# A change to a kernel

A Trainium2 kernel in raw Bass. Each change is traced through the code before it is run; then its result is given, and at the end why.

## The inputs

From the reference program:

~~~python
kernel_name = 'mk_adj_preln_d2_adj_r2_d45499'
_drawn_inputs = setup_inputs
def setup_inputs(seed: int=0):
    np.random.seed(seed)
    _w = jnp.asarray
    def _rec_inputs():
        import jax
        import jax.numpy as jnp
        _gk = jax.random.key(seed)
        x = -8.776e-05 + 1 * jax.random.normal(jax.random.fold_in(_gk, 1), (10000, 128), jnp.float32)
        _a = jax.random.bernoulli(jax.random.fold_in(_gk, 2), 0.0016, (10000, 10000))
        _a = jnp.logical_or(_a, jnp.eye(10000, dtype=bool))
        _af = _a.astype(jnp.float32)
        _af = _af * jax.random.uniform(jax.random.fold_in(_gk, 3), (10000, 10000), jnp.float32, 0.05, 1)
        adj = _af
        return (x, adj)
    x, adj = _rec_inputs()
    def _L0_gnn_setup():
        import jax, jax.numpy as jnp
        import numpy as np
        N_USER = 10000
        N_ITEM = 10000
        HID = 128
        key = jax.random.key(seed)
        k1, k2, k3, k4, k5, k6, k7 = jax.random.split(key, 7)
        scale = 1.0 / np.sqrt(HID)
        return {'user_feat': jax.random.normal(k1, (N_USER, HID), dtype=jnp.float32), 'item_feat': jax.random.normal(k2, (N_ITEM, HID), dtype=jnp.float32), 'adj': jax.random.uniform(k3, (N_USER, N_ITEM), dtype=jnp.float32), 'W_item': jax.random.uniform(k4, (HID, HID), dtype=jnp.float32, minval=-scale, maxval=scale), 'b_item': jax.random.uniform(k5, (HID,), dtype=jnp.float32, minval=-scale, maxval=scale), 'W_user': jax.random.uniform(k6, (HID, HID), dtype=jnp.float32, minval=-scale, maxval=scale), 'b_user': jax.random.uniform(k7, (HID,), dtype=jnp.float32, minval=-scale, maxval=scale)}
    _L0_gnn_all = _L0_gnn_setup()
    _L0_gnn_in = {k: v for k, v in _L0_gnn_all.items() if k in ('item_feat', 'W_item', 'b_item', 'W_user', 'b_user')}
    del _L0_gnn_all
    def _L1_gnn_setup():
        import jax, jax.numpy as jnp
        import numpy as np
        key = jax.random.key(seed)
        k1, k2, k3, k4 = jax.random.split(key, 4)
        N, F_in, F_out = (4096, 128, 128)
        x = jax.random.normal(k1, (N, F_in), dtype=jnp.float32)
        adj = jax.random.uniform(k2, (N, N), dtype=jnp.float32)
        lim = 1.0 / np.sqrt(F_in)
        W = jax.random.uniform(k3, (F_out, F_in), dtype=jnp.float32, minval=-lim, maxval=lim)
        b = jax.random.uniform(k4, (F_out,), dtype=jnp.float32, minval=-lim, maxval=lim)
        return {'x': x, 'adj': adj, 'W': W, 'b': b}
    _L1_gnn_all = _L1_gnn_setup()
    _L1_gnn_in = {k: v for k, v in _L1_gnn_all.items() if k in ('W', 'b')}
    del _L1_gnn_all
    return {'x': x, 'adj': adj, 'L0_gnn_item_feat': _L0_gnn_in['item_feat'], 'L0_gnn_W_item': _L0_gnn_in['W_item'], 'L0_gnn_b_item': _L0_gnn_in['b_item'], 'L0_gnn_W_user': _L0_gnn_in['W_user'], 'L0_gnn_b_user': _L0_gnn_in['b_user'], 'L1_gnn_W': _L1_gnn_in['W'], 'L1_gnn_b': _L1_gnn_in['b']}
def setup_inputs(seed=0):
    import zlib
    import numpy as np
    out = dict(_drawn_inputs(seed))
    spreads = {}
    factors = {}
    for name, (base, spread) in spreads.items():
        noise = np.random.default_rng([zlib.crc32(name.encode()), seed]).standard_normal(out[name].shape)
        drawn = base * np.exp(spread * noise) if base else spread * noise
        out[name] = jnp.asarray(drawn.astype(out[name].dtype))
    for name, factor in factors.items():
        out[name] = (out[name] * factor).astype(out[name].dtype)
    return out
~~~

## The kernel

This version passes the check below. Parts that the changes do not touch are left out, as marked.

~~~python
import concourse.bass as bass
from concourse import mybir
from contextlib import ExitStack
F32 = mybir.dt.float32
F32R = mybir.dt.float32r
ALU = mybir.AluOpType
ACT = mybir.ActivationFunctionType
N = 10000
F = 128
ROWS = 125
CHUNKS = 4
BLOCK = ROWS * CHUNKS
BLOCKS = N // BLOCK
GROUP = CHUNKS * BLOCK
SECTION = 4
SECTIONS = BLOCKS // SECTION
SLOTS = 4
PER_SLOT = BLOCKS // SLOTS
SPLIT = 8
NATIVE = BLOCKS - SPLIT
HALF = GROUP // 2
RING = 4
LN_EPS = 1e-5
def done(n):
    return n + 1
def stored(n):
    return 16 * (n + 1)
def loaded(n):
    return 16 * n
def wait_alone(eng, semaphore, value, passed):
    eng.wait_ge(semaphore, value)
    eng.sem_inc(passed, 1)
def is_split(g):
    return g < SPLIT
def column_blocks(section):
    known = SECTION * section
    last = [known - 1] if section else []
    natives = [g for g in list(range(known, BLOCKS)) + list(range(known - 1)) if not is_split(g)]
    splits = [g for g in list(range(known, BLOCKS)) + list(range(known)) if is_split(g)]
    natives = [g for g in natives if g not in last]
    splits = [g for g in splits if g not in last]
    return natives[:2] + spread(natives[2:], splits) + last
# ... lines 43 to 45 left out
HELD = BLOCKS - SPLIT
# ... lines 47 to 65 left out
def gnn_two_layers(nc, x, adj_t, item_t, w_item_t, b_item4, w_user_t, b_user, w_out_t, b_out4, out):
    ctx = ExitStack()
    with ctx:
        def sb(name, shape, dt=F32):
            return ctx.enter_context(nc.sbuf_tensor(name, shape, dt))
        def bank(name):
            return ctx.enter_context(nc.psum_tensor(name, [128, 512], F32))
        def sem(name):
            return ctx.enter_context(nc.semaphore(name))
        x1_dram = nc.dram_tensor("x1_dram", (BLOCKS, ROWS, CHUNKS * F), F32, kind="Internal").ap()
        part_dram = nc.dram_tensor("part_dram", (BLOCKS, F, BLOCK), F32, kind="Internal").ap()
        h_high = sb("h_high", [ROWS, SPLIT * CHUNKS * F], F32R)
        h_low = sb("h_low", [ROWS, SPLIT * CHUNKS * F], F32R)
        h_whole = sb("h_whole", [ROWS, NATIVE * CHUNKS * F])
        s_high = sb("s_high", [ROWS, SPLIT * CHUNKS * F], F32R)
        s_low = sb("s_low", [ROWS, SPLIT * CHUNKS * F], F32R)
        s_whole = sb("s_whole", [ROWS, NATIVE * CHUNKS * F])
        adj_high = [sb(f"adj_high{i}", [ROWS, HALF], F32R) for i in range(RING)]
        adj_low = [sb(f"adj_low{i}", [ROWS, HALF], F32R) for i in range(RING)]
        d_sb = sb("d_sb", [ROWS, BLOCKS * CHUNKS])
        adj_sb = [sb(f"adj{i}", [128, GROUP]) for i in range(SLOTS)]
        acc = sb("acc", [ROWS, GROUP])
        fold = sb("fold", [128, BLOCK])
        ident = sb("ident", [128, 128])
        ones_col = sb("ones_col", [128, 1])
        ones_row = sb("ones_row", [1, 128])
        minus_half = sb("minus_half", [ROWS, CHUNKS])
        wu = sb("wu", [F, F])
        wo = sb("wo", [F, F])
        bu = sb("bu", [F, 1])
        bo_all = sb("bo_all", [ROWS, CHUNKS * F])
        x_in = sb("x_in", [ROWS, CHUNKS, F])
        normed = sb("normed", [ROWS, CHUNKS, F])
        x1 = sb("x1", [ROWS, CHUNKS, F])
        turned = sb("turned", [F, BLOCK])
        r_t = sb("r_t", [F, BLOCK])
        part = sb("part", [F, BLOCK])
        w_item = fold[:, 0:F]
        item_sb = [r_t, turned]
        bi_all = x1[:, :, :].rearrange("p c f -> p (c f)")
        h_tmp = [normed[:, :, :].rearrange("p c f -> p (c f)"), x_in[:, :, :].rearrange("p c f -> p (c f)")]
        b_item_row, b_out_row = h_tmp[0][0:1, :], h_tmp[1][0:1, :]
        stats = {k: sb(f"stats_{k}", [ROWS, CHUNKS, 6]) for k in "u2"}
        mv = {k: sb(f"mv_{k}", [ROWS, CHUNKS, 2]) for k in "u2"}
        var = {k: sb(f"var_{k}", [ROWS, CHUNKS]) for k in "u2"}
        rstd = {k: sb(f"rstd_{k}", [ROWS, CHUNKS]) for k in "u2"}
        deg0 = sb("deg0", [ROWS, CHUNKS])
        deg1 = sb("deg1", [ROWS, CHUNKS])
        dpow = sb("dpow", [ROWS, CHUNKS])
        dcur = sb("dcur", [ROWS, CHUNKS])
        z1, z2, ps_u, ps_r, ps_h, ps_s, ps_d = (bank(n) for n in ("z1", "z2", "ps_u", "ps_r", "ps_h", "ps_s", "ps_d"))
        z_banks = [z1, z2]
        consts_in = sem("consts_in")
        consts_set = sem("consts_set")
        ident_zero = sem("ident_zero")
        item_in = [sem(f"item_in{i}") for i in range(2)]
        bias_mm = sem("bias_mm")
        bias_done = sem("bias_done")
        h_mm = sem("h_mm")
        h_done = sem("h_done")
        adj_in = [sem(f"adj_in{i}") for i in range(SLOTS)]
# ... lines 127 to 129 left out
        natives_used = sem("natives_used")
        row_sums = sem("row_sums")
        waits_passed = sem("waits_passed")
        STAGES = ("u_stats", "u_aggr", "u_var", "u_rstd", "u_norm", "u_turned", "u_relu", "u_added",
                  "z1_summed", "r_relu", "r_turned", "x1_made", "l2_stats", "l2_aggr", "l2_var", "l2_rstd",
                  "h2_norm", "h2_turned", "h2_relu", "sup_mm", "sup_bias", "s_scaled", "s_high", "s_made",
                  "x1s_made",
                  "fold_half", "fold_made", "deg_mm", "deg_zero", "deg_safe", "deg_pow", "d_cur", "d_made",
                  "part_made", "zt_made", "zt_turned", "out_made")
        STAGES_DMA = ("xu_in", "xr_in", "x1_stored", "part_stored", "part_in", "x1_in", "out_stored")
        S = {n: sem(n) for n in STAGES + STAGES_DMA}
        part_zero = sem("part_zero")
        h_sum = sem("h_sum")
        h_high_made = sem("h_high_made")
# ... lines 144 to 153 left out
        def before_is_split(b, section):
            return b <= SPLIT if isinstance(b, int) else section < SPLIT // SECTION
# ... lines 156 to 162 left out
        def whole_block(features, i):
            return features[:, i * CHUNKS * F:(i + 1) * CHUNKS * F]
        def second_loads(t, v, p):
            return loads_before(v) + (v + 1) * (t - SECTION * v) + p // SLOTS
        @block.sync
        def _(sp):
            for dst, src in ((w_item, w_item_t), (wu[:, :], w_user_t), (wo[:, :], w_out_t), (bu[:, :], b_user),
                             (b_item_row, b_item4), (b_out_row, b_out4)):
                sp.dma_start(dst, src).then_inc(consts_in, 16)
            def natives_up_to(section, p):
                return sum(not is_split(g) for g in column_blocks(section)[:p + 1])
            def pass1(b, section, first):
                for p, g in enumerate(column_blocks(section)):
# ... lines 176 to 181 left out
                                                       for q in range(SECTIONS))
                        if not first or natives > 0:
                            wait_alone(sp, natives_used, natives, waits_passed)
                    sp.dma_start(adj_sb[p % SLOTS][:, :], adj_t[b, g]).then_inc(adj_in[p % SLOTS], 16)
            def pass2(t, v, first, half):
                order = second_blocks(v)
                for p, g in enumerate(order):
# ... lines 189 to 207 left out
        def _(pool):
            for name in ("u_rstd", "l2_rstd", "deg_pow"):
                pool.sem_inc(S[name], 1)
            pool.memset(ident[:, :], 0.0).then_inc(ident_zero, 1)
            pool.memset(ones_col[:, :], 1.0).then_inc(consts_set, 1)
            pool.memset(ones_row[:, :], 1.0).then_inc(consts_set, 1)
            pool.memset(minus_half[:, :], -0.5).then_inc(consts_set, 1)
            pool.wait_ge(ident_zero, 1)
            pool.affine_select(out=ident[:, :], in_=ident[:, :], compare_op=ALU.not_equal, fill=1.0, base=0,
                               pattern=[[-1, 128]], channel_multiplier=1).then_inc(consts_set, 1)
            for i in range(2):
                pool.dma_start(item_sb[i][:, :], item_t[i]).then_inc(item_in[i], 16)
            with pool.Fori(2, BLOCKS - 1, 2) as i:
                for k in range(2):
                    wait_alone(pool, h_mm, i + k - 1, waits_passed)
                    pool.dma_start(item_sb[k][:, :], item_t[i + k]).then_inc(item_in[k], 16)
            pool.wait_ge(consts_set, 4)
            def power(dst, src, wait_on, signal, k):
                pool.wait_ge(S[wait_on], done(k + 1))
# ... lines 227 to 256 left out
            second_pass(pool, pass2)
        @block.scalar
        def _(act):
            for name in ("u_relu", "r_relu", "h2_relu", "part_made"):
                act.sem_inc(S[name], 1)
            for name in ("x1_stored", "out_stored"):
                act.sem_inc(S[name], 16)
            act.wait_ge(part_zero, 1)
            for b in range(SECTION):
                act.dma_start(part_dram[b], part[:, :]).then_inc(S["part_stored"], 16)
            act.wait_ge(consts_in, 96)
            with act.Fori(0, SPLIT - 1, 2) as i:
                for k in range(2):
                    act.wait_ge(h_sum, i + k + 1)
                    act.activation(h_high[:, bass.ts(i + k, CHUNKS * F)], h_tmp[k], ACT.Copy).then_inc(h_high_made, 1)
            def round_half(m, ring, p, half):
                if not isinstance(m, int) or m >= RING:
                    act.wait_ge(halves_used, m - RING + 1)
                act.activation(adj_high[ring % RING][:, :], adj_sb[p % SLOTS][0:ROWS, half * HALF:(half + 1) * HALF],
                               ACT.Copy).then_inc(highs_made, 1)
            def store_x1(e):
                act.wait_ge(S["x1s_made"], done(e + 1))
                act.dma_start(x1_dram[e], x1[:, :, :].rearrange("p c f -> p (c f)")).then_inc(S["x1_stored"], 16)
            def relu_h2(e):
                act.wait_ge(S["h2_turned"], done(e + 1))
                act.activation(turned[:, :], ps_h[:, 0:BLOCK], ACT.Relu).then_inc(S["h2_relu"], 1)
            def pass1(b, section, first):
                n = 0
                for p, g in enumerate(column_blocks(section)):
                    if p == 7:
                        act.wait_ge(S["u_turned"], done(b + 1))
                        if not first:
                            act.wait_ge(S["sup_mm"], done(b - 1))
                        act.activation(turned[:, :], ps_u[:, 0:BLOCK], ACT.Relu).then_inc(S["u_relu"], 1)
                    if p == 13 and not first:
                        act.wait_ge(S["u_added"], done(b + 1))
                        relu_h2(b - 1)
                    if p == BLOCKS - 1 and not first:
                        store_x1(b - 1)
                    if is_split(g):
                        act.wait_ge(adj_in[p % SLOTS], 16 * (PER_SLOT * b + p // SLOTS + 1))
# ... lines 298 to 317 left out
                    S["out_stored"], 16)
            def pass2(t, v, first, half):
                if first:
                    relu_h2(BLOCKS - 1)
                    store_x1(BLOCKS - 1)
                    act.wait_ge(halves_used, 2 * SPLIT * BLOCKS)
                    for g in range(HELD, BLOCKS):
                        act.activation(whole_block(h_high, g - HELD), whole_block(s_whole, g - SPLIT),
# ... lines 326 to 338 left out
            act.wait_ge(S["out_stored"], stored(BLOCKS))
        @block.vector
        def _(dve):
            for name in ("u_stats", "u_aggr", "u_var", "u_norm", "x1_made", "l2_stats", "l2_aggr", "l2_var",
                         "h2_norm", "sup_bias", "s_scaled", "s_high", "s_made", "x1s_made", "fold_half",
                         "fold_made", "deg_zero", "deg_safe", "d_cur", "d_made", "zt_made", "out_made"):
                dve.sem_inc(S[name], 1)
            dve.memset(part[:, :], 0.0).then_inc(part_zero, 1)
            dve.wait_ge(bias_mm, 2)
            dve.tensor_copy(bi_all, ps_u[0:ROWS, :]).then_inc(bias_done, 1)
            dve.tensor_copy(bo_all[:, :], ps_h[0:ROWS, :]).then_inc(bias_done, 1)
            dve.wait_ge(bias_done, 2)
            def split_h(i, k, ps):
                wait_alone(dve, h_mm, i + k + 1, waits_passed)
                dve.tensor_tensor(h_tmp[k], ps[0:ROWS, :], bi_all, ALU.add).then_inc(h_sum, 1)
                at = bass.ts(i + k, CHUNKS * F)
                wait_alone(dve, h_high_made, i + k + 1, waits_passed)
                dve.tensor_tensor(h_low[:, at], h_tmp[k], h_high[:, at].bitcast(F32), ALU.subtract).then_inc(h_done, 1)
            with dve.Fori(0, SPLIT - 1, 2) as i:
                for k, ps in enumerate((ps_s, ps_r)):
                    split_h(i, k, ps)
            with dve.Fori(SPLIT, BLOCKS - 1, 2) as i:
                for k, ps in enumerate((ps_s, ps_r)):
                    wait_alone(dve, h_mm, i + k + 1, waits_passed)
                    dve.tensor_tensor(h_whole[:, bass.ts(i + k - SPLIT, CHUNKS * F)], ps[0:ROWS, :], bi_all,
                                      ALU.add).then_inc(h_done, 1)
            def ln_stats(src, key, n):
                for c in range(CHUNKS):
                    last = dve.bn_stats(stats[key][:, c, :], src[:, c, :])
                return last
            def ln_start(src, key, prefix, k):
                ln_stats(src, key, k).then_inc(S[prefix + "_stats"], 1)
                wait_alone(dve, S[prefix + "_stats"], done(k + 1), waits_passed)
                for c in range(CHUNKS):
                    last = dve.bn_aggr(mv[key][:, c, :], stats[key][:, c, :])
                last.then_inc(S[prefix + "_aggr"], 1)
                dve.wait_ge(S[prefix + "_aggr"], done(k + 1))
                dve.tensor_scalar(var[key][:, :], mv[key][:, :, 1], LN_EPS, None, ALU.add).then_inc(
                    S[prefix + "_var"], 1)
            def ln_apply(dst, src, key, prefix, k, signal):
                dve.wait_ge(S[prefix + "_rstd"], done(k + 1))
                for c in range(CHUNKS):
                    last = dve.tensor_scalar(dst[:, c, :], src[:, c, :], mv[key][:, c, 0:1], rstd[key][:, c:c + 1],
                                             ALU.subtract, ALU.mult)
                last.then_inc(S[signal], 1)
            def degrees(e):
                dve.wait_ge(S["deg_mm"], done(e + 1))
                dve.tensor_scalar(deg0[:, :], ps_d[0:ROWS, 0:CHUNKS], 1.0, 0.0, ALU.add, ALU.is_equal).then_inc(
                    S["deg_zero"], 1)
                dve.wait_ge(S["deg_zero"], done(e + 1))
                dve.scalar_tensor_tensor(out=deg1[:, :], in0=ps_d[0:ROWS, 0:CHUNKS], scalar=1.0, in1=deg0[:, :],
                                         op0=ALU.add, op1=ALU.add).then_inc(S["deg_safe"], 1)
            def scales(e):
                dve.wait_ge(S["deg_pow"], done(e + 1))
                dve.tensor_tensor(dcur[:, :], dpow[:, :], deg0[:, :], ALU.subtract).then_inc(S["d_cur"], 1)
                wait_alone(dve, S["d_cur"], done(e + 1), waits_passed)
                dve.tensor_copy(d_sb[:, bass.ts(e, CHUNKS)], dcur[:, :]).then_inc(S["d_made"], 1)
            def first_residual(e):
                dve.wait_ge(S["r_turned"], done(e + 1))
                dve.wait_ge(S["xr_in"], loaded(e + 1))
                dve.wait_ge(S["x1_stored"], stored(e))
                dve.tensor_tensor(x1[:, :, :].rearrange("p c f -> p (c f)"), ps_r[0:ROWS, :],
                                  x_in[:, :, :].rearrange("p c f -> p (c f)"), ALU.add).then_inc(S["x1_made"], 1)
                dve.wait_ge(S["x1_made"], done(e + 1))
                ln_start(x1, "2", "l2", e)
            def second_norm(e):
                ln_apply(normed, x1, "2", "l2", e, "h2_norm")
            def second_features(e, split):
                dve.wait_ge(S["sup_mm"], done(e + 1))
                dve.tensor_tensor(normed[:, :, :].rearrange("p c f -> p (c f)"), ps_s[0:ROWS, :], bo_all[:, :],
                                  ALU.add).then_inc(S["sup_bias"], 1)
                dve.wait_ge(S["sup_bias"], done(e + 1))
                for c in range(CHUNKS):
                    last = dve.tensor_scalar(normed[:, c, :], normed[:, c, :], dcur[:, c:c + 1], None, ALU.mult)
                last.then_inc(S["s_scaled"], 1)
                s_e = normed[:, :, :].rearrange("p c f -> p (c f)")
                wait_alone(dve, S["s_scaled"], done(e + 1), waits_passed)
                if split:
                    at = bass.ts(e, CHUNKS * F)
                    dve.tensor_copy(s_high[:, at], s_e).then_inc(S["s_high"], 1)
                    wait_alone(dve, S["s_high"], done(e + 1), waits_passed)
                    dve.tensor_tensor(s_low[:, at], s_e, s_high[:, at].bitcast(F32), ALU.subtract).then_inc(
                        S["s_made"], 1)
                else:
                    dve.tensor_copy(s_whole[:, bass.ts(e - SPLIT, CHUNKS * F)], s_e).then_inc(S["s_made"], 1)
                for c in range(CHUNKS):
                    last = dve.scalar_tensor_tensor(out=x1[:, c, :], in0=normed[:, c, :], scalar=dcur[:, c:c + 1],
                                                    in1=x1[:, c, :], op0=ALU.mult, op1=ALU.add)
                last.then_inc(S["x1s_made"], 1)
            def take_low(m, ring, p, half):
                if not isinstance(m, int) or m >= RING:
                    dve.wait_ge(halves_used, m - RING + 1)
# ... lines 431 to 433 left out
            def pass1(b, section, first):
                n = 0
                for p, g in enumerate(column_blocks(section)):
                    if p == 2:
                        dve.wait_ge(S["xu_in"], loaded(b + 1))
                        ln_start(x_in, "u", "u", b)
                    if p == 3:
                        dve.wait_ge(S["u_turned"], done(b))
                        ln_apply(normed, x_in, "u", "u", b, "u_norm")
                    if not first:
                        if p == 5:
                            degrees(b - 1)
                        if p == 8:
                            first_residual(b - 1)
                        if p == 9:
                            scales(b - 1)
                        if p == 10:
                            dve.wait_ge(S["u_turned"], done(b + 1))
                            second_norm(b - 1)
                        if p == 17:
                            second_features(b - 1, before_is_split(b, section))
                    if is_split(g):
                        for half in range(2):
                            take_low(2 * SPLIT * b + n, n, p, half)
                            n += 1
                    dve.wait_ge(adj_in[p % SLOTS], 16 * (PER_SLOT * b + p // SLOTS + 1))
                    if p == 1:
                        if not first:
                            dve.wait_ge(S["fold_made"], done(b))
                        dve.tensor_tensor(acc[:, :], adj_sb[0][0:ROWS, :], adj_sb[1][0:ROWS, :], ALU.add).then_inc(
                            row_sums, 2)
                    if p > 1:
                        dve.wait_ge(row_sums, BLOCKS * b + p)
                        dve.tensor_tensor(acc[:, :], acc[:, :], adj_sb[p % SLOTS][0:ROWS, :], ALU.add).then_inc(
                            row_sums, 1)
                dve.wait_ge(row_sums, BLOCKS * (b + 1))
                dve.tensor_tensor(acc[:, 0:HALF], acc[:, 0:HALF], acc[:, HALF:], ALU.add).then_inc(S["fold_half"], 1)
                dve.wait_ge(S["fold_half"], done(b + 1))
                dve.wait_ge(S["deg_mm"], done(b))
                dve.tensor_tensor(fold[0:ROWS, :], acc[:, 0:BLOCK], acc[:, BLOCK:HALF], ALU.add).then_inc(
                    S["fold_made"], 1)
            def take_sum(t, v, half):
                dve.wait_ge(halves_used, halves_before(t, v))
# ... lines 477 to 492 left out
            def pass2(t, v, first, half):
                if first:
                    degrees(BLOCKS - 1)
                    first_residual(BLOCKS - 1)
                    scales(BLOCKS - 1)
                    second_norm(BLOCKS - 1)
                    second_features(BLOCKS - 1, False)
                    for g in range(HELD, BLOCKS):
                        dve.wait_ge(held_high, g - HELD + 1)
# ... lines 502 to 518 left out
        def _(pe):
            for name in ("u_turned", "u_added", "z1_summed", "r_turned", "h2_turned", "sup_mm", "deg_mm",
                         "zt_turned"):
                pe.sem_inc(S[name], 1)
            pe.wait_ge(consts_in, 96)
            pe.wait_ge(consts_set, 4)
            for ps, row in ((ps_u, b_item_row), (ps_h, b_out_row)):
                pe.matmul(ps[0:ROWS, :], ones_row[:, 0:ROWS], row, start=True, stop=True).then_inc(bias_mm, 1)
            def item_block(i, k, ps):
                for c in range(CHUNKS):
                    last = pe.matmul(ps[0:ROWS, c * F:(c + 1) * F], item_sb[k][:, c * ROWS:(c + 1) * ROWS], w_item,
                                     start=True, stop=True)
                last.then_inc(h_mm, 1)
            for k, ps in enumerate((ps_s, ps_r)):
                pe.wait_ge(item_in[k], 16)
                item_block(k, k, ps)
            with pe.Fori(2, BLOCKS - 1, 2) as i:
                for k, ps in enumerate((ps_s, ps_r)):
                    pe.wait_ge(h_done, i + k - 1)
                    pe.wait_ge(item_in[k], 8 * i + 16)
                    item_block(i + k, k, ps)
            pe.wait_ge(h_done, BLOCKS)
            def tile(features, i, c):
                at = (i * CHUNKS + c) * F
                return features[:, at:at + F]
# ... lines 544 to 559 left out
            def turn_rows(ps, src, signal):
                for c in range(CHUNKS):
                    last = pe.transpose(ps[:, c * ROWS:(c + 1) * ROWS], src[:, c, :], ident[0:ROWS, 0:ROWS])
                last.then_inc(S[signal], 1)
# ... lines 564 to 581 left out
                turn_rows(ps_h, normed, "h2_turned")
            def support(e):
                pe.wait_ge(S["h2_relu"], done(e + 1))
                pe.wait_ge(S["s_made"], done(e))
                for c in range(CHUNKS):
                    last = pe.matmul(ps_s[0:ROWS, c * F:(c + 1) * F], turned[:, c * ROWS:(c + 1) * ROWS], wo[:, :],
                                     start=True, stop=True)
                last.then_inc(S["sup_mm"], 1)
            def pass1(b, section, first):
# ... lines 591 to 596 left out
                for p, g in enumerate(order):
# ... lines 598 to 618 left out
                        if g < known:
                            last = native_products(z2, s_whole, g - SPLIT, p, p == both[0], ends)
                        last.then_inc(natives_used, 1)
                    if p == 4:
                        pe.wait_ge(S["u_norm"], done(b + 1))
                        pe.wait_ge(S["u_relu"], done(b))
                        turn_rows(ps_u, normed, "u_turned")
                    if p == 8:
                        pe.wait_ge(S["u_relu"], done(b + 1))
                        pe.matmul(z1[:, 0:BLOCK], wu[:, :], turned[:, :], start=False, stop=False).then_inc(
                            S["u_added"], 1)
                    if not first:
                        if p == 1:
                            degree_sums(b - 1)
                        if p == 5:
                            turn_r(b - 1)
                        if p == 10:
                            turn_h2(b - 1)
# ... lines 637 to 677 left out
def build(nc, shapes):
    def dram(name, shape, kind="ExternalInput"):
        return nc.dram_tensor(name, shape, F32, kind=kind).ap()
# ... lines 681 to 683 left out
def kernel(x, adj, L0_gnn_item_feat, L0_gnn_W_item, L0_gnn_b_item, L0_gnn_W_user, L0_gnn_b_user, L1_gnn_W, L1_gnn_b):
# ... lines 685 to 691 left out
    adj_t = np.zeros((BLOCKS, BLOCKS, 128, CHUNKS, BLOCK), adj.dtype)
    adj_t[:, :, :ROWS] = adj.reshape(BLOCKS, BLOCK, BLOCKS, CHUNKS, ROWS).transpose(0, 2, 4, 3, 1)
    arrays = {
        "in_x": by_chunks(np.asarray(x)),
        "in_adj_t": adj_t.reshape(BLOCKS, BLOCKS, 128, GROUP),
        "in_item_t": np.ascontiguousarray(np.asarray(L0_gnn_item_feat).reshape(BLOCKS, BLOCK, F).transpose(0, 2, 1)),
        "in_w_item_t": np.ascontiguousarray(np.asarray(L0_gnn_W_item).T),
        "in_b_item": np.tile(np.asarray(L0_gnn_b_item), CHUNKS).reshape(1, CHUNKS * F),
        "in_w_user_t": np.ascontiguousarray(np.asarray(L0_gnn_W_user).T),
        "in_b_user": np.asarray(L0_gnn_b_user).reshape(F, 1),
        "in_w_out_t": np.ascontiguousarray(np.asarray(L1_gnn_W).T),
        "in_b_out": np.tile(np.asarray(L1_gnn_b), CHUNKS).reshape(1, CHUNKS * F),
# ... lines 704 to 710 left out
~~~

## The check

Each version is built for the chip and then run in the instruction-level simulator with its race detector on. The run must end, and the outputs must be finite and agree with the reference within bounds. A version can fail by a data race, a semaphore race, a deadlock, NaN or inf, wrong values, a read of memory that it has not written, or a refusal by the build. The simulator fills memory that was never written with NaN and refuses most reads of bytes that still belong to an earlier tile.

## Change 1, to the kernel above

~~~diff
--- before.py
+++ after.py
@@ -84,11 +84,10 @@
         adj_low = [sb(f"adj_low{i}", [ROWS, HALF], F32R) for i in range(RING)]
         d_sb = sb("d_sb", [ROWS, BLOCKS * CHUNKS])
         adj_sb = [sb(f"adj{i}", [128, GROUP]) for i in range(SLOTS)]
-        acc = sb("acc", [ROWS, GROUP])
+        acc = sb("acc", [128, GROUP])
         fold = sb("fold", [128, BLOCK])
         ident = sb("ident", [128, 128])
         ones_col = sb("ones_col", [128, 1])
-        ones_row = sb("ones_row", [1, 128])
         minus_half = sb("minus_half", [ROWS, CHUNKS])
         wu = sb("wu", [F, F])
         wo = sb("wo", [F, F])
@@ -101,11 +100,13 @@
         r_t = sb("r_t", [F, BLOCK])
         part = sb("part", [F, BLOCK])
         w_item = fold[:, 0:F]
-        item_sb = [r_t, turned]
+        ones_row = fold[0:1, F:2 * F]
+        items = [adj_sb[2], adj_sb[3], acc, adj_sb[2], adj_sb[3]]
         bi_all = x1[:, :, :].rearrange("p c f -> p (c f)")
         h_tmp = [normed[:, :, :].rearrange("p c f -> p (c f)"), x_in[:, :, :].rearrange("p c f -> p (c f)")]
         b_item_row, b_out_row = h_tmp[0][0:1, :], h_tmp[1][0:1, :]
         stats = {k: sb(f"stats_{k}", [ROWS, CHUNKS, 6]) for k in "u2"}
+        shift = {k: sb(f"shift_{k}", [ROWS, CHUNKS]) for k in "u2"}
         mv = {k: sb(f"mv_{k}", [ROWS, CHUNKS, 2]) for k in "u2"}
         var = {k: sb(f"var_{k}", [ROWS, CHUNKS]) for k in "u2"}
         rstd = {k: sb(f"rstd_{k}", [ROWS, CHUNKS]) for k in "u2"}
@@ -117,8 +118,9 @@
         z_banks = [z1, z2]
         consts_in = sem("consts_in")
         consts_set = sem("consts_set")
+        w_item_in = sem("w_item_in")
         ident_zero = sem("ident_zero")
-        item_in = [sem(f"item_in{i}") for i in range(2)]
+        item_in = [sem(f"item_in{i}") for i in range(len(items))]
         bias_mm = sem("bias_mm")
         bias_done = sem("bias_done")
         h_mm = sem("h_mm")
@@ -130,8 +132,8 @@
         natives_used = sem("natives_used")
         row_sums = sem("row_sums")
         waits_passed = sem("waits_passed")
-        STAGES = ("u_stats", "u_aggr", "u_var", "u_rstd", "u_norm", "u_turned", "u_relu", "u_added",
-                  "z1_summed", "r_relu", "r_turned", "x1_made", "l2_stats", "l2_aggr", "l2_var", "l2_rstd",
+        STAGES = ("u_stats", "u_aggr", "u_var", "u_rstd", "u_shift", "u_norm", "u_turned", "u_relu", "u_added",
+                  "z1_summed", "r_relu", "r_turned", "x1_made", "l2_stats", "l2_aggr", "l2_var", "l2_rstd", "l2_shift",
                   "h2_norm", "h2_turned", "h2_relu", "sup_mm", "sup_bias", "s_scaled", "s_high", "s_made",
                   "x1s_made",
                   "fold_half", "fold_made", "deg_mm", "deg_zero", "deg_safe", "deg_pow", "d_cur", "d_made",
@@ -166,9 +168,13 @@
             return loads_before(v) + (v + 1) * (t - SECTION * v) + p // SLOTS
         @block.sync
         def _(sp):
-            for dst, src in ((w_item, w_item_t), (wu[:, :], w_user_t), (wo[:, :], w_out_t), (bu[:, :], b_user),
-                             (b_item_row, b_item4), (b_out_row, b_out4)):
+            sp.dma_start(w_item, w_item_t).then_inc(w_item_in, 16)
+            for i in range(3):
+                sp.dma_start(items[i][:, :], item_t[i]).then_inc(item_in[i], 16)
+            for dst, src in ((b_item_row, b_item4), (b_out_row, b_out4), (wu[:, :], w_user_t), (wo[:, :], w_out_t),
+                             (bu[:, :], b_user)):
                 sp.dma_start(dst, src).then_inc(consts_in, 16)
+            held_back = []
             def natives_up_to(section, p):
                 return sum(not is_split(g) for g in column_blocks(section)[:p + 1])
             def pass1(b, section, first):
@@ -182,6 +188,15 @@
                                                        for q in range(SECTIONS))
                         if not first or natives > 0:
                             wait_alone(sp, natives_used, natives, waits_passed)
+                    if first and p in (2, 3):
+                        sp.wait_ge(h_mm, SLOTS * (p - 1))
+                        sp.dma_start(items[p + 1][:, :], item_t[p + 1]).then_inc(item_in[p + 1], 16)
+                        held_back.append((p, g))
+                        if p == 3:
+                            for q, h in held_back:
+                                sp.wait_ge(h_mm, SLOTS * (q + 2))
+                                sp.dma_start(adj_sb[q][:, :], adj_t[b, h]).then_inc(adj_in[q], 16)
+                        continue
                     sp.dma_start(adj_sb[p % SLOTS][:, :], adj_t[b, g]).then_inc(adj_in[p % SLOTS], 16)
             def pass2(t, v, first, half):
                 order = second_blocks(v)
@@ -210,17 +225,11 @@
                 pool.sem_inc(S[name], 1)
             pool.memset(ident[:, :], 0.0).then_inc(ident_zero, 1)
             pool.memset(ones_col[:, :], 1.0).then_inc(consts_set, 1)
-            pool.memset(ones_row[:, :], 1.0).then_inc(consts_set, 1)
+            pool.memset(ones_row, 1.0).then_inc(consts_set, 1)
             pool.memset(minus_half[:, :], -0.5).then_inc(consts_set, 1)
             pool.wait_ge(ident_zero, 1)
             pool.affine_select(out=ident[:, :], in_=ident[:, :], compare_op=ALU.not_equal, fill=1.0, base=0,
                                pattern=[[-1, 128]], channel_multiplier=1).then_inc(consts_set, 1)
-            for i in range(2):
-                pool.dma_start(item_sb[i][:, :], item_t[i]).then_inc(item_in[i], 16)
-            with pool.Fori(2, BLOCKS - 1, 2) as i:
-                for k in range(2):
-                    wait_alone(pool, h_mm, i + k - 1, waits_passed)
-                    pool.dma_start(item_sb[k][:, :], item_t[i + k]).then_inc(item_in[k], 16)
             pool.wait_ge(consts_set, 4)
             def power(dst, src, wait_on, signal, k):
                 pool.wait_ge(S[wait_on], done(k + 1))
@@ -257,18 +266,31 @@
             second_pass(pool, pass2)
         @block.scalar
         def _(act):
-            for name in ("u_relu", "r_relu", "h2_relu", "part_made"):
+            for name in ("u_relu", "r_relu", "h2_relu", "part_made", "u_norm", "h2_norm", "s_scaled", "s_high"):
                 act.sem_inc(S[name], 1)
             for name in ("x1_stored", "out_stored"):
                 act.sem_inc(S[name], 16)
             act.wait_ge(part_zero, 1)
             for b in range(SECTION):
                 act.dma_start(part_dram[b], part[:, :]).then_inc(S["part_stored"], 16)
-            act.wait_ge(consts_in, 96)
-            with act.Fori(0, SPLIT - 1, 2) as i:
-                for k in range(2):
-                    act.wait_ge(h_sum, i + k + 1)
-                    act.activation(h_high[:, bass.ts(i + k, CHUNKS * F)], h_tmp[k], ACT.Copy).then_inc(h_high_made, 1)
+            act.wait_ge(consts_in, 80)
+            for i in range(SPLIT):
+                act.wait_ge(h_sum, i + 1)
+                act.activation(whole_block(h_high, i), h_tmp[i % 2], ACT.Copy).then_inc(h_high_made, 1)
+            def apply_norm(src, key, prefix, k, signal):
+                act.wait_ge(S[prefix + "_shift"], done(k + 1))
+                for c in range(CHUNKS):
+                    last = act.activation(normed[:, c, :], src[:, c, :], ACT.Identity, bias=shift[key][:, c:c + 1],
+                                          scale=rstd[key][:, c:c + 1])
+                last.then_inc(S[signal], 1)
+            def scale_s(e, split):
+                act.wait_ge(S["sup_bias"], done(e + 1))
+                for c in range(CHUNKS):
+                    last = act.activation(normed[:, c, :], normed[:, c, :], ACT.Copy, scale=dcur[:, c:c + 1])
+                last.then_inc(S["s_scaled"], 1)
+                act.wait_ge(S["s_scaled"], done(e + 1))
+                to = s_high[:, bass.ts(e, CHUNKS * F)] if split else s_whole[:, bass.ts(e - SPLIT, CHUNKS * F)]
+                act.activation(to, normed[:, :, :].rearrange("p c f -> p (c f)"), ACT.Copy).then_inc(S["s_high"], 1)
             def round_half(m, ring, p, half):
                 if not isinstance(m, int) or m >= RING:
                     act.wait_ge(halves_used, m - RING + 1)
@@ -283,14 +305,22 @@
             def pass1(b, section, first):
                 n = 0
                 for p, g in enumerate(column_blocks(section)):
-                    if p == 7:
+                    if p == 4:
+                        if not first:
+                            act.wait_ge(S["x1s_made"], done(b - 1))
+                        apply_norm(x_in, "u", "u", b, "u_norm")
+                    if p == 8:
                         act.wait_ge(S["u_turned"], done(b + 1))
                         if not first:
                             act.wait_ge(S["sup_mm"], done(b - 1))
                         act.activation(turned[:, :], ps_u[:, 0:BLOCK], ACT.Relu).then_inc(S["u_relu"], 1)
+                    if p == 10 and not first:
+                        apply_norm(x1, "2", "l2", b - 1, "h2_norm")
                     if p == 13 and not first:
                         act.wait_ge(S["u_added"], done(b + 1))
                         relu_h2(b - 1)
+                    if p == 17 and not first:
+                        scale_s(b - 1, before_is_split(b, section))
                     if p == BLOCKS - 1 and not first:
                         store_x1(b - 1)
                     if is_split(g):
@@ -318,7 +348,9 @@
                     S["out_stored"], 16)
             def pass2(t, v, first, half):
                 if first:
+                    apply_norm(x1, "2", "l2", BLOCKS - 1, "h2_norm")
                     relu_h2(BLOCKS - 1)
+                    scale_s(BLOCKS - 1, False)
                     store_x1(BLOCKS - 1)
                     act.wait_ge(halves_used, 2 * SPLIT * BLOCKS)
                     for g in range(HELD, BLOCKS):
@@ -339,8 +371,8 @@
             act.wait_ge(S["out_stored"], stored(BLOCKS))
         @block.vector
         def _(dve):
-            for name in ("u_stats", "u_aggr", "u_var", "u_norm", "x1_made", "l2_stats", "l2_aggr", "l2_var",
-                         "h2_norm", "sup_bias", "s_scaled", "s_high", "s_made", "x1s_made", "fold_half",
+            for name in ("u_stats", "u_aggr", "u_var", "u_shift", "x1_made", "l2_stats", "l2_aggr", "l2_var",
+                         "l2_shift", "sup_bias", "s_made", "x1s_made", "fold_half",
                          "fold_made", "deg_zero", "deg_safe", "d_cur", "d_made", "zt_made", "out_made"):
                 dve.sem_inc(S[name], 1)
             dve.memset(part[:, :], 0.0).then_inc(part_zero, 1)
@@ -348,20 +380,17 @@
             dve.tensor_copy(bi_all, ps_u[0:ROWS, :]).then_inc(bias_done, 1)
             dve.tensor_copy(bo_all[:, :], ps_h[0:ROWS, :]).then_inc(bias_done, 1)
             dve.wait_ge(bias_done, 2)
-            def split_h(i, k, ps):
-                wait_alone(dve, h_mm, i + k + 1, waits_passed)
-                dve.tensor_tensor(h_tmp[k], ps[0:ROWS, :], bi_all, ALU.add).then_inc(h_sum, 1)
-                at = bass.ts(i + k, CHUNKS * F)
-                wait_alone(dve, h_high_made, i + k + 1, waits_passed)
-                dve.tensor_tensor(h_low[:, at], h_tmp[k], h_high[:, at].bitcast(F32), ALU.subtract).then_inc(h_done, 1)
-            with dve.Fori(0, SPLIT - 1, 2) as i:
-                for k, ps in enumerate((ps_s, ps_r)):
-                    split_h(i, k, ps)
-            with dve.Fori(SPLIT, BLOCKS - 1, 2) as i:
-                for k, ps in enumerate((ps_s, ps_r)):
-                    wait_alone(dve, h_mm, i + k + 1, waits_passed)
-                    dve.tensor_tensor(h_whole[:, bass.ts(i + k - SPLIT, CHUNKS * F)], ps[0:ROWS, :], bi_all,
-                                      ALU.add).then_inc(h_done, 1)
+            for i in range(BLOCKS):
+                ps = (ps_s, ps_r)[i % 2]
+                dve.wait_ge(h_mm, i + 1)
+                if i < SPLIT:
+                    dve.tensor_tensor(h_tmp[i % 2], ps[0:ROWS, :], bi_all, ALU.add).then_inc(h_sum, 1)
+                    dve.wait_ge(h_high_made, i + 1)
+                    dve.tensor_tensor(whole_block(h_low, i), h_tmp[i % 2], whole_block(h_high, i).bitcast(F32),
+                                      ALU.subtract).then_inc(h_done, 1)
+                else:
+                    dve.tensor_tensor(whole_block(h_whole, i - SPLIT), ps[0:ROWS, :], bi_all, ALU.add).then_inc(
+                        h_done, 1)
             def ln_stats(src, key, n):
                 for c in range(CHUNKS):
                     last = dve.bn_stats(stats[key][:, c, :], src[:, c, :])
@@ -375,12 +404,10 @@
                 dve.wait_ge(S[prefix + "_aggr"], done(k + 1))
                 dve.tensor_scalar(var[key][:, :], mv[key][:, :, 1], LN_EPS, None, ALU.add).then_inc(
                     S[prefix + "_var"], 1)
-            def ln_apply(dst, src, key, prefix, k, signal):
+            def ln_shift(key, prefix, k):
                 dve.wait_ge(S[prefix + "_rstd"], done(k + 1))
-                for c in range(CHUNKS):
-                    last = dve.tensor_scalar(dst[:, c, :], src[:, c, :], mv[key][:, c, 0:1], rstd[key][:, c:c + 1],
-                                             ALU.subtract, ALU.mult)
-                last.then_inc(S[signal], 1)
+                dve.scalar_tensor_tensor(out=shift[key][:, :], in0=mv[key][:, :, 0], scalar=-1.0, in1=rstd[key][:, :],
+                                         op0=ALU.mult, op1=ALU.mult).then_inc(S[prefix + "_shift"], 1)
             def degrees(e):
                 dve.wait_ge(S["deg_mm"], done(e + 1))
                 dve.tensor_scalar(deg0[:, :], ps_d[0:ROWS, 0:CHUNKS], 1.0, 0.0, ALU.add, ALU.is_equal).then_inc(
@@ -401,26 +428,18 @@
                                   x_in[:, :, :].rearrange("p c f -> p (c f)"), ALU.add).then_inc(S["x1_made"], 1)
                 dve.wait_ge(S["x1_made"], done(e + 1))
                 ln_start(x1, "2", "l2", e)
-            def second_norm(e):
-                ln_apply(normed, x1, "2", "l2", e, "h2_norm")
-            def second_features(e, split):
+            def support_bias(e):
                 dve.wait_ge(S["sup_mm"], done(e + 1))
                 dve.tensor_tensor(normed[:, :, :].rearrange("p c f -> p (c f)"), ps_s[0:ROWS, :], bo_all[:, :],
                                   ALU.add).then_inc(S["sup_bias"], 1)
-                dve.wait_ge(S["sup_bias"], done(e + 1))
-                for c in range(CHUNKS):
-                    last = dve.tensor_scalar(normed[:, c, :], normed[:, c, :], dcur[:, c:c + 1], None, ALU.mult)
-                last.then_inc(S["s_scaled"], 1)
-                s_e = normed[:, :, :].rearrange("p c f -> p (c f)")
-                wait_alone(dve, S["s_scaled"], done(e + 1), waits_passed)
+            def second_features(e, split):
                 if split:
                     at = bass.ts(e, CHUNKS * F)
-                    dve.tensor_copy(s_high[:, at], s_e).then_inc(S["s_high"], 1)
                     wait_alone(dve, S["s_high"], done(e + 1), waits_passed)
-                    dve.tensor_tensor(s_low[:, at], s_e, s_high[:, at].bitcast(F32), ALU.subtract).then_inc(
-                        S["s_made"], 1)
-                else:
-                    dve.tensor_copy(s_whole[:, bass.ts(e - SPLIT, CHUNKS * F)], s_e).then_inc(S["s_made"], 1)
+                    dve.tensor_tensor(s_low[:, at], normed[:, :, :].rearrange("p c f -> p (c f)"),
+                                      s_high[:, at].bitcast(F32), ALU.subtract).then_inc(S["s_made"], 1)
+                dve.wait_ge(S["s_scaled"], done(e + 1))
+                dve.wait_ge(S["s_high"], done(e + 1))
                 for c in range(CHUNKS):
                     last = dve.scalar_tensor_tensor(out=x1[:, c, :], in0=normed[:, c, :], scalar=dcur[:, c:c + 1],
                                                     in1=x1[:, c, :], op0=ALU.mult, op1=ALU.add)
@@ -438,19 +457,19 @@
                         dve.wait_ge(S["xu_in"], loaded(b + 1))
                         ln_start(x_in, "u", "u", b)
                     if p == 3:
-                        dve.wait_ge(S["u_turned"], done(b))
-                        ln_apply(normed, x_in, "u", "u", b, "u_norm")
+                        ln_shift("u", "u", b)
                     if not first:
                         if p == 5:
                             degrees(b - 1)
+                        if p == 7:
+                            first_residual(b - 1)
                         if p == 8:
-                            first_residual(b - 1)
+                            scales(b - 1)
                         if p == 9:
-                            scales(b - 1)
-                        if p == 10:
-                            dve.wait_ge(S["u_turned"], done(b + 1))
-                            second_norm(b - 1)
-                        if p == 17:
+                            ln_shift("2", "l2", b - 1)
+                        if p == 16:
+                            support_bias(b - 1)
+                        if p == 18:
                             second_features(b - 1, before_is_split(b, section))
                     if is_split(g):
                         for half in range(2):
@@ -460,17 +479,17 @@
                     if p == 1:
                         if not first:
                             dve.wait_ge(S["fold_made"], done(b))
-                        dve.tensor_tensor(acc[:, :], adj_sb[0][0:ROWS, :], adj_sb[1][0:ROWS, :], ALU.add).then_inc(
+                        dve.tensor_tensor(acc[0:ROWS, :], adj_sb[0][0:ROWS, :], adj_sb[1][0:ROWS, :], ALU.add).then_inc(
                             row_sums, 2)
                     if p > 1:
                         dve.wait_ge(row_sums, BLOCKS * b + p)
-                        dve.tensor_tensor(acc[:, :], acc[:, :], adj_sb[p % SLOTS][0:ROWS, :], ALU.add).then_inc(
+                        dve.tensor_tensor(acc[0:ROWS, :], acc[0:ROWS, :], adj_sb[p % SLOTS][0:ROWS, :], ALU.add).then_inc(
                             row_sums, 1)
                 dve.wait_ge(row_sums, BLOCKS * (b + 1))
-                dve.tensor_tensor(acc[:, 0:HALF], acc[:, 0:HALF], acc[:, HALF:], ALU.add).then_inc(S["fold_half"], 1)
+                dve.tensor_tensor(acc[0:ROWS, 0:HALF], acc[0:ROWS, 0:HALF], acc[0:ROWS, HALF:], ALU.add).then_inc(S["fold_half"], 1)
                 dve.wait_ge(S["fold_half"], done(b + 1))
                 dve.wait_ge(S["deg_mm"], done(b))
-                dve.tensor_tensor(fold[0:ROWS, :], acc[:, 0:BLOCK], acc[:, BLOCK:HALF], ALU.add).then_inc(
+                dve.tensor_tensor(fold[0:ROWS, :], acc[0:ROWS, 0:BLOCK], acc[0:ROWS, BLOCK:HALF], ALU.add).then_inc(
                     S["fold_made"], 1)
             def take_sum(t, v, half):
                 dve.wait_ge(halves_used, halves_before(t, v))
@@ -495,7 +514,8 @@
                     degrees(BLOCKS - 1)
                     first_residual(BLOCKS - 1)
                     scales(BLOCKS - 1)
-                    second_norm(BLOCKS - 1)
+                    ln_shift("2", "l2", BLOCKS - 1)
+                    support_bias(BLOCKS - 1)
                     second_features(BLOCKS - 1, False)
                     for g in range(HELD, BLOCKS):
                         dve.wait_ge(held_high, g - HELD + 1)
@@ -520,23 +540,23 @@
             for name in ("u_turned", "u_added", "z1_summed", "r_turned", "h2_turned", "sup_mm", "deg_mm",
                          "zt_turned"):
                 pe.sem_inc(S[name], 1)
-            pe.wait_ge(consts_in, 96)
+            pe.wait_ge(consts_in, 32)
+            pe.wait_ge(w_item_in, 16)
             pe.wait_ge(consts_set, 4)
             for ps, row in ((ps_u, b_item_row), (ps_h, b_out_row)):
                 pe.matmul(ps[0:ROWS, :], ones_row[:, 0:ROWS], row, start=True, stop=True).then_inc(bias_mm, 1)
-            def item_block(i, k, ps):
-                for c in range(CHUNKS):
-                    last = pe.matmul(ps[0:ROWS, c * F:(c + 1) * F], item_sb[k][:, c * ROWS:(c + 1) * ROWS], w_item,
+            for i in range(BLOCKS):
+                ps = (ps_s, ps_r)[i % 2]
+                if i % CHUNKS == 0:
+                    pe.wait_ge(item_in[i // CHUNKS], 16)
+                if i >= 2:
+                    pe.wait_ge(h_done, i - 1)
+                for c in range(CHUNKS):
+                    at = (i % CHUNKS * CHUNKS + c) * ROWS
+                    last = pe.matmul(ps[0:ROWS, c * F:(c + 1) * F], items[i // CHUNKS][:, at:at + ROWS], w_item,
                                      start=True, stop=True)
                 last.then_inc(h_mm, 1)
-            for k, ps in enumerate((ps_s, ps_r)):
-                pe.wait_ge(item_in[k], 16)
-                item_block(k, k, ps)
-            with pe.Fori(2, BLOCKS - 1, 2) as i:
-                for k, ps in enumerate((ps_s, ps_r)):
-                    pe.wait_ge(h_done, i + k - 1)
-                    pe.wait_ge(item_in[k], 8 * i + 16)
-                    item_block(i + k, k, ps)
+            pe.wait_ge(consts_in, 80)
             pe.wait_ge(h_done, BLOCKS)
             def tile(features, i, c):
                 at = (i * CHUNKS + c) * F
@@ -619,18 +639,18 @@
                         if g < known:
                             last = native_products(z2, s_whole, g - SPLIT, p, p == both[0], ends)
                         last.then_inc(natives_used, 1)
-                    if p == 4:
+                    if p == 5:
                         pe.wait_ge(S["u_norm"], done(b + 1))
                         pe.wait_ge(S["u_relu"], done(b))
                         turn_rows(ps_u, normed, "u_turned")
-                    if p == 8:
+                    if p == 9:
                         pe.wait_ge(S["u_relu"], done(b + 1))
                         pe.matmul(z1[:, 0:BLOCK], wu[:, :], turned[:, :], start=False, stop=False).then_inc(
                             S["u_added"], 1)
                     if not first:
                         if p == 1:
                             degree_sums(b - 1)
-                        if p == 5:
+                        if p == 4:
                             turn_r(b - 1)
                         if p == 10:
                             turn_h2(b - 1)
@@ -694,7 +714,8 @@
     arrays = {
         "in_x": by_chunks(np.asarray(x)),
         "in_adj_t": adj_t.reshape(BLOCKS, BLOCKS, 128, GROUP),
-        "in_item_t": np.ascontiguousarray(np.asarray(L0_gnn_item_feat).reshape(BLOCKS, BLOCK, F).transpose(0, 2, 1)),
+        "in_item_t": np.ascontiguousarray(np.asarray(L0_gnn_item_feat).reshape(
+            SECTIONS, GROUP, F).transpose(0, 2, 1)),
         "in_w_item_t": np.ascontiguousarray(np.asarray(L0_gnn_W_item).T),
         "in_b_item": np.tile(np.asarray(L0_gnn_b_item), CHUNKS).reshape(1, CHUNKS * F),
         "in_w_user_t": np.ascontiguousarray(np.asarray(L0_gnn_W_user).T),
~~~

### Trace

1. Hunks in order.
 - `acc` grows to 128 rows. `ones_row` becomes `fold[0:1, F:2 * F]`. `items` alias `adj_sb[2]`, `adj_sb[3]` and `acc`. `shift` is new.
 - `w_item_in`, three more `item_in` (five in all), `u_shift` and `l2_shift` are new semaphores.
 - Sync issues w_item, items 0–2, then five loads on `consts_in`. In the first pass it loads items 3–4 and holds back two adj loads.
 - Pool loses the item loads.
 - Scalar gains `apply_norm` and `scale_s`, and the `h_high` loop is unrolled.
 - Vector: `split_h` is unrolled, `ln_apply` becomes `ln_shift`, and `second_features` is divided. `acc` is sliced to `0:ROWS`.
 - PE: item loop unrolled, waits of 32 then 80 on `consts_in`, `p` positions moved.
 - Host: `in_item_t` becomes (5, 128, 2000).

2. Do the item aliases collide?
 - GROUP is 4*500 = 2000 and each item holds four 500-column blocks, so `[128, 2000]` fits. For i=19 the offset is (3*4+c)*125, at most 1875, ending at 2000.
 - Item 3 overwrites `adj_sb[2]` after `sp.wait_ge(h_mm, SLOTS * (p - 1))`, which is 4 at p=2. Blocks 0–3 have been read.
 - Item 4 waits for 8, so blocks 4–7 have been read.
 - The held-back adj loads wait for 16 and 20, after blocks 12–15 and 16–19.
 - `acc` holds blocks 8–11. Vector writes it only after its own loop has waited `h_mm` up to 20.
 - Could sync block vector here? Vector's item loop needs no adj load, so `h_mm` reaches 20 freely. Closed.

3. Is `ones_row` sound in `fold`? Pool writes columns 128–255 of row 0 and counts toward `consts_set` 4. w_item's DMA writes columns 0–127, so the two are disjoint. The first write of `fold` by vector comes after `bias_mm` 2 and `h_mm` 20. Closed. The SBUF growth is small: two `[125, 4]` tiles, less the old row.

4. Which increments can meet the waits on `consts_in`?
 - Sync issues in turn `b_item_row`, `b_out_row`, `wu`, `wo` and `bu`, each with `.then_inc(consts_in, 16)`, with no wait between them. All five may be in flight.
 - Scalar's `act.wait_ge(consts_in, 80)` asks for all 5*16. That total admits one meaning.
 - PE now has `pe.wait_ge(consts_in, 32)` and then `pe.matmul(ps[0:ROWS, :], ones_row[:, 0:ROWS], row, ...)` on `b_item_row` and `b_out_row`. The old wait was 96, all six loads.
 - Can 32 be met without the two bias rows? 16 from `b_item_row` plus 16 from `bu` gives 32, as does `wu` plus `wo`.
 - Does one queue order the completions? The Trainium skill's page "DMA: Bandwidth & Descriptors" states that completion is not FIFO per issuing engine, and that with two DMAs in flight on one semaphore an intermediate wait can pass before the earlier one has landed. Partial engine counts can be mixed too.
 - Does another wait cover the rows? `pe.wait_ge(w_item_in, 16)` concerns an earlier DMA, and `consts_set` is pool's. `pe.wait_ge(consts_in, 80)` comes after the item loop, too late for the bias matmuls.
 - So different increments can meet the wait for 32, and the row reads are unordered with their DMA writes. This stands.

5. Are `normed` and `shift` ordered?
 - Scalar writes `normed` at p=4 after `x1s_made` done(b-1), which is b, covering e up to b-2.
 - PE turns it at p=5 after `u_norm`. Scalar passes `u_turned` done(b+1) at p=8 before the p=10 norm. Closed.
 - `support_bias` writes `normed` after `sup_mm`, which follows h2's turn and Relu.
 - The formula `rstd*x - mean*rstd` matches the old norm, and `shift` follows `rstd` through `u_rstd`. `dcur` reaches scalar through `sup_bias`, since vector ran `scales` earlier.
 - Reuse of `x_in` and `rstd` in the next block rests partly on pool lines left out.

6. Do the moved semaphores keep their counts?
 - The starting increments of `u_norm`, `h2_norm`, `s_scaled` and `s_high` move to scalar. `scale_s` raises `s_scaled` and `s_high` once for every e.
 - `s_made` is the question. The old `else` branch had `dve.tensor_copy(s_whole...).then_inc(S["s_made"], 1)`. In the new `second_features` only `if split:` raises it, and `scale_s` does not.
 - `before_is_split` makes e=0..7 split, so `s_made` reaches 1+8 = 9.
 - PE's unchanged `support` waits `S["s_made"], done(e)`. For e=8 that is 9, which is met. For e=9 it is 10, and no printed line raises it.
 - Then `sup_mm` for e=9 never comes, and vector's `support_bias(9)` stops behind it. This is a hang in a middle block, on every schedule by the printed lines.

7. Remaining places.
 - ACT writes fp32r `s_high` and vector reads it bitcast after `s_high`, as `h_high` does.
 - `tensor_tensor` and `scalar_tensor_tensor` inputs all start at partition 0, so no quadrant mismatch arises.
 - `ps_s` and `ps_r` alternate under `h_done` i-1, so no bank is rewritten before vector has read it.
 - The body of `build` that declares `item_t` is partly left out and is not judged.

8. Weighing. Two faults stand. The hang at `support(9)` is certain, but it comes many blocks into pass 1. The wait for 32 stands at the start of PE's program. Five unordered DMA increments can meet it whatever the timing of the run, so an ordering check objects there, before block 9 is reached. Were same-queue DMA increments treated as ordered, the hang would be the result. The forecast is a semaphore race on `consts_in`, with the deadlock on `s_made` next in line.

Verdict before the run: it fails with a semaphore race (chance of passing: 3 in 100).

### Result

The version failed with a semaphore race.

~~~text
SemaphoreRace: PE (I-8654) waits for semaphore $100 consts_in >= 32, which can be met by SP (I-56) (incremented it to 16), SP (I-57) (incremented it to 32) and also by SP (I-59) (incremented it to 64), SP (I-60) (incremented it to 80): on hardware the wait may pass after either.
~~~

## Trying a fix

Step 4 of the trace found this fault. PE (I-8654) is `pe.wait_ge(consts_in, 32)`; the message's SP (I-56), (I-57), (I-59) and (I-60) are among the five loads. Here the rows get a count apart from `wu`, `wo` and `bu`. Step 6's missing `s_made` increment is mended too.

~~~diff
--- before.py
+++ after.py
@@ -172,6 +172,7 @@
             for i in range(3):
                 sp.dma_start(items[i][:, :], item_t[i]).then_inc(item_in[i], 16)
-            for dst, src in ((b_item_row, b_item4), (b_out_row, b_out4), (wu[:, :], w_user_t), (wo[:, :], w_out_t),
-                             (bu[:, :], b_user)):
+            for dst, src in ((b_item_row, b_item4), (b_out_row, b_out4)):
+                sp.dma_start(dst, src).then_inc(w_item_in, 16)
+            for dst, src in ((wu[:, :], w_user_t), (wo[:, :], w_out_t), (bu[:, :], b_user)):
                 sp.dma_start(dst, src).then_inc(consts_in, 16)
             held_back = []
@@ -274,5 +275,5 @@
             for b in range(SECTION):
                 act.dma_start(part_dram[b], part[:, :]).then_inc(S["part_stored"], 16)
-            act.wait_ge(consts_in, 80)
+            act.wait_ge(consts_in, 48)
             for i in range(SPLIT):
                 act.wait_ge(h_sum, i + 1)
@@ -439,4 +440,6 @@
                     dve.tensor_tensor(s_low[:, at], normed[:, :, :].rearrange("p c f -> p (c f)"),
                                       s_high[:, at].bitcast(F32), ALU.subtract).then_inc(S["s_made"], 1)
+                else:
+                    wait_alone(dve, S["s_high"], done(e + 1), S["s_made"])
                 dve.wait_ge(S["s_scaled"], done(e + 1))
                 dve.wait_ge(S["s_high"], done(e + 1))
@@ -541,6 +544,5 @@
                          "zt_turned"):
                 pe.sem_inc(S[name], 1)
-            pe.wait_ge(consts_in, 32)
-            pe.wait_ge(w_item_in, 16)
+            pe.wait_ge(w_item_in, 48)
             pe.wait_ge(consts_set, 4)
             for ps, row in ((ps_u, b_item_row), (ps_h, b_out_row)):
@@ -557,5 +559,5 @@
                                      start=True, stop=True)
                 last.then_inc(h_mm, 1)
-            pe.wait_ge(consts_in, 80)
+            pe.wait_ge(consts_in, 48)
             pe.wait_ge(h_done, BLOCKS)
             def tile(features, i, c):
~~~

`w_item_in` now counts three DMAs and PE waits for all 48; `consts_in` counts the other three, and both its waits ask for all 48. Neither total can be met early. For blocks 8 to 19 vector raises `s_made` only after `s_high` shows the scalar write of `s_whole` complete, so `support(9)` proceeds. No memory or semaphore is added. The risk is an ordering in a left-out line, around `x_in` or `rstd`, that the first fault hid. Chance of passing: 69 in 100.

The patched version passed the check.

The pass confirms that three DMAs counted to a full 48 on each semaphore leave no ambiguous wait, and that nothing left out fails the check. It cures the fault and keeps the early bias matmuls. `support` waits for the previous block's `s_made`, as before the change, though its `ps_s` reuse needs only `sup_bias`. The `s_made` hunk was not tested alone, and the patched version was not run on a chip.

## Why change 1 failed

A wait below the full total of several DMAs in flight on one semaphore does not say which of them have landed. The rule comes from the message and from the Trainium skill's page on DMA. Before the change PE waited for 96, all six loads, so the wait had one meaning. A chip could read rows that have not landed; not run.

The second fault has its own rule: a count that is waited for one higher with each block must be raised once per block, whichever branch runs. Before the change the `else` branch's `tensor_copy` supplied it.

The trace in hindsight. The forecast was right; step 4 decided it, though the pairs it gave as examples are not the pair of late loads that the message names. The counts of steps 4 and 6 hold. Step 3 speaks of SBUF growth, but the use per partition falls: the two `shift` tiles add 32 bytes, the removed `ones_row` frees 512, and the three added rows of `acc` take nothing more per partition. The second fault, in step 6, was not reached in the failing run; the patched version raises `s_made` for every e, so its pass does not show the hang itself. The result settles the closing doubt whether same-queue DMA increments count as ordered: the checker does not order them. Step 5 rested partly on left-out pool lines and step 7 left `build` unjudged; the patched version's pass shows no fault there, but does not prove the reasoning.

To carry over. When a wait for all DMA loads on a shared semaphore is lowered to a part of the total, check whether any other loads in flight on it could supply that count; give the loads needed early their own semaphore and wait for its full total. When work moves to another engine, check that each branch still raises every count that is waited for.
